# A change to a kernel

A Trainium2 kernel in Tile. Each change is traced through the code before it is run; then its result is given, and at the end why.

## The inputs

From the reference program:

~~~python
kernel_name = 'mk_hybrid_d1_jaxref_r8_c911b9'
~~~

The reference program's inputs, by name, type and shape:

~~~text
L0_attn_a_x: float32 [4, 512, 256]
L0_attn_a_norm_w: float32 [256]
L0_attn_a_in_proj_w: float32 [512, 256]
L0_attn_a_conv_w: float32 [4, 256, 256]
L0_attn_a_conv_b: float32 [256]
L0_attn_a_x_proj_w: float32 [96, 256]
L0_attn_a_dt_proj_w: float32 [256, 64]
L0_attn_a_dt_proj_b: float32 [256]
L0_attn_a_A_log: float32 [256, 16]
L0_attn_a_D: float32 [256]
L0_attn_a_out_proj_w: float32 [256, 256]
L0_attn_b_W_in: float32 [256, 1312]
L0_attn_b_A_log: float32 [64]
L0_attn_b_dt_bias: float32 [64]
L0_attn_b_B_norm_bias: float32 [1, 64]
L0_attn_b_C_norm_bias: float32 [1, 64]
L0_attn_b_W_out: float32 [512, 256]
L0_ffn_router_w: float32 [256, 8]
L0_ffn_router_b: float32 [8]
L0_ffn_expert_w: float32 [8, 256, 256]
L0_ffn_expert_b: float32 [8, 256]
L0_ffn_proj_w: float32 [256, 256]
L0_ffn_proj_b: float32 [256]
L0_ffn_norm_w: float32 [256]
~~~

## The kernel

This version passes the check below. Parts that the changes do not touch are left out, as marked.

~~~python
import math
from contextlib import ExitStack
import concourse.bass as bass
import concourse.tile as tile
from concourse import mybir
# ... lines 6 to 11 stand in the diff
PSUM = bass.MemoryType.PSUM
DRAM = bass.MemoryType.DRAM
P = 128
B, L, D = 4, 512, 256
NT = L // P
KB = D // P
N_STATE, DT_RANK = 16, 64
E = 8
DI, NH, HD, DS = 512, 64, 8, 64
# ... lines 21 to 29 left out
SSD_ROWS = [("dt_bias", NH), ("A_log", NH), ("B_bias", DS), ("C_bias", DS)]
COLS = ["norm_w", "conv_b", "dt_b", "D"]
def bc(ap, axis, n):
    a = ap.unsqueeze(axis)
    shape = list(a.shape)
    shape[axis] = n
    return a.to_broadcast(shape)
def offsets(rows):
    at, out = 0, {}
    for name, n in rows:
        out[name] = (at, at + n)
        at += n
    return out, at
@with_exitstack
def block_kernel(ctx: ExitStack, tc: tile.TileContext, a: dict, out: bass.AP):
    nc = tc.nc
    V, S, G, T = nc.vector, nc.scalar, nc.gpsimd, nc.tensor
# ... lines 47 to 52 stand in the diff
        nc.sync.dma_start(out=xb, in_=a["x"][b].rearrange("(i p) d -> p i d", p=P))
# ... lines 54 to 63 stand in the diff
    G.memset(half_pi, math.pi / 2)
    ones = ctile([P, P], "ones")
    G.memset(ones, 1.0)
    def mask(name, op, base, step, mult):
        m = ctile([P, P], name)
        G.affine_select(
# ... lines 70 to 74 left out
    after = mask("after", ALU.is_gt, 0, -1, 1)
    nxt = mask("nxt", ALU.is_equal, -1, -1, 1)
    wrap = mask("wrap", ALU.is_equal, P - 1, -1, P)
    pref = ctile([P, NT, E], "pref")
    for e in range(E):
        G.memset(pref[:, :, e : e + 1], float(E - e))
# ... lines 81 to 104 stand in the diff
        mv = pool.tile([P, NT, 2], F32, tag="mv", name=f"mv_{name}")
# ... lines 106 to 112 stand in the diff
            V.tensor_scalar(xn[:, i, :], xb[:, i, :], mv[:, i, 0:1], rs[:, i : i + 1], ALU.subtract, ALU.mult)
        return xn
    def turned(pool, psum, src, name, evac):
        t = pool.tile([P, KB, L], F32, tag="turned", name=f"turned_{name}")
        for k in range(KB):
            pt = psum.tile([P, L], F32, tag="mm", name=f"pt_{name}_{k}")
            for i in range(NT):
                T.transpose(pt[:, i * P : (i + 1) * P], src[:, i, k * P : (k + 1) * P], ident)
            evac(k, t[:, k, :], pt)
        return t
    def log1p_exp(pool, shape, relu, mag, name):
        e = pool.tile(shape, F32, tag="sp_e", name=f"sp_e_{name}")
        S.activation(e, mag, AF.Exp, scale=-1.0)
        ln = pool.tile(shape, F32, tag="sp_ln", name=f"sp_ln_{name}")
        S.activation(ln, e, AF.Ln, bias=one)
        d = pool.tile(shape, F32, tag="sp_d", name=f"sp_d_{name}")
        V.tensor_scalar(d, e, 1.0, -1.0, ALU.add, ALU.add)
        V.tensor_tensor(d, e, d, ALU.subtract)
        V.tensor_tensor(ln, ln, d, ALU.add)
        sp = pool.tile(shape, F32, tag="sp", name=f"sp_{name}", bufs=2)
        V.tensor_tensor(sp, relu, ln, ALU.add)
        return sp
# ... lines 135 to 276 stand in the diff
        f = pool.tile([P, NT, E], F32, tag="r_f", name=f"r_f_{name}", bufs=4)
        V.tensor_tensor(f, lg, bc(m, 2, E), ALU.is_equal)
        V.tensor_tensor(f, f, pref, ALU.mult)
        t = pool.tile([P, NT], F32, tag="r_t", name=f"r_t_{name}")
        V.tensor_reduce(t, f, AX.X, ALU.max)
        V.tensor_tensor(f, f, bc(t, 2, E), ALU.is_equal)
        return m, f
    def moe(name, last):
# ... lines 285 to 292 stand in the diff
            def front(b):
                nm = f"{name}{b}"
# ... lines 295 to 324 stand in the diff
                V.tensor_tensor(w2, w2, w1, ALU.mult)
                V.tensor_tensor(f1, f1, bc(w1, 2, E), ALU.mult)
                V.tensor_tensor(f2, f2, bc(w2, 2, E), ALU.mult)
                fw = pool.tile([P, NT, E], F32, tag="fw", name=f"fw_{nm}")
                V.tensor_tensor(fw, f1, f2, ALU.add)
# ... lines 330 to 397 stand in the diff
        nc.sync.dma_start(out=out[b].rearrange("(i p) d -> p i d", p=P), in_=x[b])
    def ssd(w_in, w_out, rows, at):
        with (
            tc.tile_pool(name="s", bufs=1) as pool,
            tc.tile_pool(name="s2", bufs=2) as pool2,
            tc.tile_pool(name="s_ps", bufs=2, space=PSUM) as psum,
            tc.tile_pool(name="s_pd", bufs=2, space=PSUM) as pd_pool,
            tc.tile_pool(name="s_py", bufs=2, space=PSUM) as py_pool,
        ):
            a_row = row(rows, at, "A_log")
            S.activation(a_row, a_row, AF.Exp)
            V.tensor_scalar_mul(a_row, a_row, -1.0)
            bias_bc = rows[:, at["B_bias"][0] : at["C_bias"][1]]
            c_bias = row(rows, at, "C_bias")
            V.tensor_scalar_mul(c_bias, c_bias, DS ** -0.5)
            def front(b):
                xb = x[b]
                nm = f"s{b}"
# ... lines 416 to 422 stand in the diff
                    for c, (lo, n) in enumerate(((0, DI), (DI, DI), (2 * DI, D_REST))):
                        pm = psum.tile([P, L], F32, tag="mm", name=f"pp_{nm}_{i}_{c}")
                        for k in range(KB):
                            T.matmul(
                                pm[:, :n], xt[:, k, i * P : (i + 1) * P], w_in[:, k, lo : lo + n],
                                start=(k == 0), stop=(k == KB - 1),
                            )
                        if c < 2:
                            S.activation((zs, xs)[c][:, i, :], pm, AF.Silu)
# ... lines 432 to 441 left out
                mag, relu, dt = small("mag"), small("relu"), small("dt")
# ... lines 443 to 455 left out
                pa = psum.tile([P, L], F32, tag="mm", name=f"pa_{nm}")
# ... lines 457 to 459 left out
                for i in range(1, NT):
                    lo = i * (DS // 2)
# ... lines 462 to 471 left out
                sin, cos = small("sin", (P, NT, DS // 2)), small("cos", (P, NT, DS // 2))
                S.activation(sin, r.rearrange("p (i j) -> p i j", i=NT), AF.Sin)
                S.activation(r, r, AF.Abs)
                S.activation(cos, r.rearrange("p (i j) -> p i j", i=NT), AF.Sin, bias=half_pi, scale=-1.0)
                yield
                cur = rest[:, :, : 2 * DS]
                wide = (P, NT, 2 * DS)
                sq = small("sq", wide)
# ... lines 480 to 486 stand in the diff
                        V.scalar_tensor_tensor(
                            part, part, rr[:, 2 * i + g : 2 * i + g + 1], bias_bc[:, g * DS : (g + 1) * DS],
                            ALU.mult, ALU.mult,
                        )
                yield
                tcos, tsin, rot = small("tcos", wide), small("tsin", wide), small("rot", wide, 2)
                for dst, by in ((tcos, cos), (tsin, sin)):
                    V.tensor_tensor(
                        dst.rearrange("p i (q j) -> p i q j", q=4), cur.rearrange("p i (q j) -> p i q j", q=4),
# ... lines 496 to 504 left out
                for g, dst in enumerate((bT, cT)):
                    pt = psum.tile([P, L], F32, tag="mm", name=f"pbc_{nm}_{g}")
# ... lines 507 to 509 left out
                pg = psum.tile([P, L], F32, tag="mm", name=f"pg_{nm}")
# ... lines 511 to 522 left out
                pc = psum.tile([P, L], F32, tag="mm", name=f"pcs_{nm}")
# ... lines 524 to 527 left out
                pw = psum.tile([P, L], F32, tag="mm", name=f"ptot_{nm}")
# ... lines 529 to 537 left out
                pn = psum.tile([P, L], F32, tag="mm", name=f"pn_{nm}")
# ... lines 539 to 547 left out
                def spread(t):
                    return bc(t.rearrange("p i h -> p (i h)"), 2, HD)
                xw = pool2.tile([P, NT, DI], F32, tag="xw", name=f"xw_{nm}")
                V.tensor_tensor(per_head(xw), per_head(xs), spread(wt), ALU.mult)
                G.tensor_tensor(per_head(xs), per_head(xs), spread(ld), ALU.mult)
                ss_y = pool2.tile([P, NT], F32, tag="ss_y", name=f"ss_y_{nm}")
                ready[b] = dict(
# ... lines 555 to 561 stand in the diff
                steps = pool2.tile([P, HH, P], F32, tag="steps", name=f"steps_{un}")
                G.affine_select(
                    out=steps, in_=bc(c["d_a"][:, i, h0 : h0 + HH], 2, P), compare_op=ALU.is_ge, fill=0.0,
                    base=0, pattern=[[0, HH], [1, P]], channel_multiplier=-1,
                )
                m = pool2.tile([P, HH, P], F32, tag="m", name=f"m_{un}")
                for q in range(0, HH, 8):
                    pd = pd_pool.tile([P, 8, P], F32, tag="pd", name=f"pd_{un}_{q}")
                    for h in range(0, 8, 4):
                        T.matmul(
                            pd[:, h : h + 4, :].rearrange("p h l -> p (h l)"), after,
                            steps[:, q + h : q + h + 4, :].rearrange("p h l -> p (h l)"),
# ... lines 574 to 581 left out
                    sums[b] = py_pool.tile([P, DI], F32, tag="py", name=f"py_{c['nm']}_{i}")
# ... lines 583 to 587 left out
            def chunk_end(b, i):
                c = ready[b]
                nm, y, state = c["nm"], c["y"], states.get(b)
                V.tensor_tensor(y[:, i, :], y[:, i, :], sums[b], ALU.add)
                if state is not None:
                    po = py_pool.tile([P, DI], F32, tag="py", name=f"po_{nm}_{i}")
                    T.matmul(po, c["cT"][:, i * P : (i + 1) * P], state, start=True, stop=True)
                    off = pool2.tile([P, DI], F32, tag="off", name=f"off_{nm}_{i}")
                    V.tensor_tensor(heads(off), heads(po), bc(c["ends"][:, 0, i, :], 2, HD), ALU.mult)
                    G.tensor_tensor(y[:, i, :], y[:, i, :], off, ALU.add)
                if i < NT - 1:
                    pst = psum.tile([P, L], F32, tag="mm", name=f"pst_{nm}_{i}")
                    xe = pool2.tile([P, DI], F32, tag="xe", name=f"xe_{nm}_{i}")
                    G.tensor_tensor(heads(xe), heads(c["xw"][:, i, :]), bc(c["ends"][:, 1, i, :], 2, HD), ALU.mult)
                    T.matmul(pst[:DS, :], c["rot"][:, i, :DS], xe, start=True, stop=True)
                    new = pool2.tile([DS, DI], F32, tag="state", name=f"state_{nm}_{i}")
                    if state is None:
                        V.tensor_copy(new, pst[:DS, :])
                    else:
                        V.tensor_tensor(heads(new), heads(state), bc(c["total"][:, i, :], 2, HD), ALU.mult)
                        V.tensor_tensor(new, new, pst[:DS, :], ALU.add)
                    states[b] = new
                sqy = pool2.tile([P, DI], F32, tag="off", name=f"sqy_{nm}_{i}")
                S.activation(sqy, y[:, i, :], AF.Square, accum_out=c["ss_y"][:, i : i + 1])
# ... lines 612 to 618 stand in the diff
                    )
                    pt = psum.tile([P, L], F32, tag="mm", name=f"pyt_{nm}_{i}")
                    for k in range(DI // P):
                        ks = slice(k * P, (k + 1) * P)
                        T.transpose(pt[:, ks], y[:, i, ks], ident)
                    yt = pool2.tile([P, DI], F32, tag="off", name=f"yt_{nm}_{i}")
                    V.tensor_copy(yt, pt)
                    po = psum.tile([P, L], F32, tag="mm", name=f"po2_{nm}_{i}")
                    for k in range(DI // P):
# ... lines 628 to 633 left out
            def advance(work):
                if work and next(work[0], "done") == "done":
                    work.pop(0)
            for _ in front(0):
                pass
            late, beside = None, []
            for b in range(B):
                beside = beside + ([front(b + 1)] if b + 1 < B else [])
                for i in range(NT):
                    for h0 in range(0, NH, HH):
# ... lines 644 to 647 left out
                        def late(b=b, i=i, h0=h0, m=m):
# ... lines 649 to 657 left out
                else:
                    beside = [gated(b)]
    mamba()
    with tc.tile_pool(name="s_w", bufs=1) as wp:
        at, n = offsets(SSD_ROWS)
# ... lines 663 to 666 left out
        w_out = wp.tile([P, DI // P, D], F32, tag="w_out", name="w_out")
        nc.sync.dma_start(out=w_out, in_=a["W_out"].rearrange("(k p) f -> p k f", p=P))
        moe("e", False)
        ssd(w_in, w_out, ssd_rows, at)
    moe("f", True)
def _laid_out(i):
    import numpy as np
    a, s, f = ({k[len(p):]: np.asarray(v) for k, v in i.items() if k.startswith(p)}
               for p in ("L0_attn_a_", "L0_attn_b_", "L0_ffn_"))
# ... lines 676 to 682 stand in the diff
        "dt_projT": a["dt_proj_w"].T,
        "A_log": a["A_log"],
        "out_wT": a["out_proj_w"].T,
        "W_in": s["W_in"],
        "W_out": s["W_out"],
        "ssd_rows": np.concatenate(
            [s["dt_bias"], s["A_log"], s["B_norm_bias"].ravel(), s["C_norm_bias"].ravel()]
# ... lines 690 to 709 left out
~~~

## The check

Each version is built for the chip and then run in the instruction-level simulator with its race detector on. The run must end, and the outputs must be finite and agree with the reference within bounds. A version can fail by a data race, a semaphore race, a deadlock, NaN or inf, wrong values, a read of memory that it has not written, or a refusal by the build. The simulator fills memory that was never written with NaN and refuses most reads of bytes that still belong to an earlier tile. Tile gives a tile its slot at its first write; tiles of one tag take their slots in the order in which the code first writes them, while other ready work may be reordered; a deadlock over slots is found when the kernel is built. The race detector takes semaphore waits and drains, with what follows from them, as order. Queue order serves between TensorE's matmuls and transposes, except in the row-tile case below; on another engine it does not order a compute instruction's write after an earlier compute instruction's read, whatever the distance. It also counts as data races, when nothing orders them, two engines on one PSUM bank and 32-partition quadrant, reads included; two matmuls from different row tiles of one tiling mode into one bank and quadrant; and two Pool instructions in which different Q7 cores both read or both write the same 16 partitions, the cores being counted from each operand's start partition. A wait on an engine's compute instruction covers its earlier compute instructions. Most reads of SBUF or PSUM bytes last written under another tensor's name are refused, padding included.

## Change 1, to the kernel above

~~~diff
--- before.py
+++ after.py
@@ -6,6 +6,7 @@
 from concourse._compat import with_exitstack
 from concourse.masks import make_identity
 F32 = mybir.dt.float32
+F32R = mybir.dt.float32r
 AF = mybir.ActivationFunctionType
 ALU = mybir.AluOpType
 AX = mybir.AxisListType
@@ -47,6 +48,8 @@
     const = ctx.enter_context(tc.tile_pool(name="const", bufs=1))
     def ctile(shape, name):
         return const.tile(shape, F32, tag=name, name=name)
+    def ctile_r(shape, name):
+        return const.tile(shape, F32R, tag=name, name=name)
     x = []
     for b in range(B):
         xb = ctile([P, NT, D], f"x{b}")
@@ -54,10 +57,10 @@
         x.append(xb)
     ident = ctile([P, P], "ident")
     make_identity(nc, ident)
-    eps5 = ctile([P, 1], "eps5")
-    G.memset(eps5, 1e-5)
-    eps6 = ctile([P, 1], "eps6")
-    G.memset(eps6, 1e-6)
+    minus_half = ctile([P, 2 * NT], "minus_half")
+    G.memset(minus_half, -0.5)
+    euler = ctile([P, NT], "euler")
+    G.memset(euler, math.e)
     one = ctile([P, 1], "one")
     G.memset(one, 1.0)
     half_pi = ctile([P, 1], "half_pi")
@@ -81,24 +84,37 @@
     moe_at, moe_n = offsets(MOE_ROWS)
     moe_rows = ctile([P, moe_n], "moe_rows")
     nc.scalar.dma_start(out=moe_rows, in_=a["moe_rows"].partition_broadcast(P))
-    router_w = ctile([P, KB, E], "router_w")
-    nc.scalar.dma_start(out=router_w, in_=a["router_w"].rearrange("(k p) e -> p k e", p=P))
-    expert_w = ctile([P, KB, E, D], "expert_w")
-    proj_w = ctile([P, KB, D], "proj_w")
-    def load_moe():
+    router_w = ctile_r([P, KB, 2, E], "router_w")
+    expert_h = ctile_r([P, KB, E, D], "expert_h")
+    expert_l = ctile_r([P, KB, E, D], "expert_l")
+    proj_h = ctile_r([P, KB, D], "proj_h")
+    proj_l = ctile_r([P, KB, D], "proj_l")
+    def split(hi, lo, src, low):
+        S.copy(hi, src)
+        low.tensor_tensor(lo, src, hi.bitcast(F32), ALU.subtract)
+    def load_moe(pool):
+        r = pool.tile([P, KB, E], F32, tag="raw_r", name="raw_router")
+        nc.scalar.dma_start(out=r, in_=a["router_w"].rearrange("(k p) e -> p k e", p=P))
+        split(router_w[:, :, 0, :], router_w[:, :, 1, :], r, G)
         for k in range(KB):
-            nc.scalar.dma_start(
-                out=expert_w[:, k], in_=a["expert_w"][:, k * P : (k + 1) * P, :].rearrange("e p f -> p e f")
-            )
-        nc.scalar.dma_start(out=proj_w, in_=a["proj_w"].rearrange("(k p) f -> p k f", p=P))
+            for h in range(2):
+                es = slice(h * E // 2, (h + 1) * E // 2)
+                r = pool.tile([P, E // 2, D], F32, tag="raw", name=f"raw_expert_{k}_{h}")
+                nc.scalar.dma_start(
+                    out=r, in_=a["expert_w"][es, k * P : (k + 1) * P, :].rearrange("e p f -> p e f")
+                )
+                split(expert_h[:, k, es], expert_l[:, k, es], r, G)
+        r = pool.tile([P, KB, D], F32, tag="raw_p", name="raw_proj")
+        nc.scalar.dma_start(out=r, in_=a["proj_w"].rearrange("(k p) f -> p k f", p=P))
+        split(proj_h, proj_l, r, G)
     def row(rows, at, name):
         lo, hi = at[name]
         return rows[:, lo:hi]
     def inv_sqrt(pool, src, n, name, scale, eps):
         sd = pool.tile([P, n], F32, tag="sd", name=f"sd_{name}")
-        S.activation(sd, src, AF.Sqrt, bias=eps, scale=scale)
+        V.tensor_scalar(sd, src, scale, eps, ALU.mult, ALU.add)
         rs = pool.tile([P, n], F32, tag="rs", name=f"rs_{name}", bufs=4)
-        V.reciprocal(rs, sd)
+        G.tensor_tensor(rs, sd, minus_half[:, :n], ALU.pow)
         return rs
     def moments(pool, xb, name):
         st = pool.tile([P, NT, 6], F32, tag="st", name=f"st_{name}")
@@ -106,7 +122,7 @@
         for i in range(NT):
             V.bn_stats(st[:, i, :], xb[:, i, :])
             V.bn_aggr(mv[:, i, :], st[:, i, :])
-        return mv, inv_sqrt(pool, mv[:, :, 1], NT, name, 1.0, eps5)
+        return mv, inv_sqrt(pool, mv[:, :, 1], NT, name, 1.0, 1e-5)
     def normed(pool, xb, mv, rs, tag, name):
         xn = pool.tile([P, NT, D], F32, tag=tag, name=f"{tag}_{name}")
         for i in range(NT):
@@ -135,142 +151,205 @@
     def mamba():
         with (
             tc.tile_pool(name="m_w", bufs=1) as wp,
-            tc.tile_pool(name="m", bufs=1) as pool,
-            tc.tile_pool(name="m2", bufs=2) as pool2,
-            tc.tile_pool(name="m_dram", bufs=2, space=DRAM) as dram,
-            tc.tile_pool(name="m_ps", bufs=6, space=PSUM) as psum,
-            tc.tile_pool(name="m_acc", bufs=1, space=PSUM) as acc,
+            tc.tile_pool(name="m_ps", bufs=2, space=PSUM) as psum,
         ):
-            def wtile(shape, name):
-                return wp.tile(shape, F32, tag=name, name=name)
-            in_w = wtile([P, KB, 2 * D], "in_w")
-            nc.sync.dma_start(out=in_w, in_=a["in_wT"].rearrange("(k p) f -> p k f", p=P))
+            def wtile(shape, name, dtype=F32):
+                return wp.tile(shape, dtype, tag=name, name=name)
+            conv_h = wtile([P, KB, 4, D], "conv_h", F32R)
+            conv_l = wtile([P, KB, 4, D], "conv_l", F32R)
+            zw_h = wtile([P, KB, D], "zw_h", F32R)
+            zw_l = wtile([P, KB, D], "zw_l", F32R)
             cols = wtile([P, len(COLS), KB], "cols")
             nc.scalar.dma_start(out=cols, in_=a["cols"])
-            conv_w = wtile([P, 4, KB, D], "conv_w")
-            for t in range(4):
-                nc.sync.dma_start(out=conv_w[:, t], in_=a["conv_w"][t].rearrange("(k p) o -> p k o", p=P))
             xp_w = wtile([P, KB, DT_RANK + 2 * N_STATE], "xp_w")
-            nc.scalar.dma_start(out=xp_w, in_=a["x_projT"].rearrange("(k p) r -> p k r", p=P))
             dt_w = wtile([DT_RANK, D], "dt_w")
-            nc.scalar.dma_start(out=dt_w, in_=a["dt_projT"])
             a_neg = wtile([P, KB, N_STATE], "a_neg")
-            nc.scalar.dma_start(out=a_neg, in_=a["A_log"].rearrange("(k p) n -> p k n", p=P))
             out_w = wtile([P, KB, D], "out_w")
-            nc.scalar.dma_start(out=out_w, in_=a["out_wT"].rearrange("(k p) f -> p k f", p=P))
-            load_moe()
-            S.activation(a_neg, a_neg, AF.Exp)
-            V.tensor_scalar_mul(a_neg, a_neg, -1.0)
             def col(name, k):
                 return cols[:, COLS.index(name), k : k + 1]
-            def front(b):
-                xb = x[b]
-                mv, rs = moments(pool2, xb, f"m{b}")
-                ms = pool2.tile([P, NT], F32, tag="ms", name=f"ms_{b}")
-                V.tensor_tensor(ms, mv[:, :, 1], rs, ALU.mult)
-                V.tensor_tensor(ms, ms, rs, ALU.mult)
-                rs2 = inv_sqrt(pool2, ms, NT, f"m2{b}", 1.0, eps5)
-                V.tensor_tensor(rs2, rs2, rs, ALU.mult)
-                hn = normed(pool, xb, mv, rs2, "hn", f"m{b}")
-                xn = normed(pool, xb, mv, rs, "xn", f"m{b}")
-                G.tensor_tensor(xb, xb, xn, ALU.add)
-                ht = turned(
-                    pool, psum, hn, f"m{b}",
-                    lambda k, dst, src: S.activation(dst, src, AF.Copy, scale=col("norm_w", k)),
-                )
-                xc = pool2.tile([P, KB, L + 3], F32, tag="xc", name=f"xc_{b}")
-                G.memset(xc[:, :, 0:3], 0.0)
-                zs = pool2.tile([P, KB, L], F32, tag="zs", name=f"zs_{b}")
-                for f in range(2 * KB):
-                    pm = psum.tile([P, L], F32, tag="mm", name=f"pin_{b}_{f}")
+            with tc.tile_pool(name="m_raw", bufs=1) as raw, tc.tile_pool(name="m_fuse", bufs=1, space=PSUM) as fuse:
+                in_x = raw.tile([P, KB, D], F32, tag="in_x", name="in_x")
+                nc.sync.dma_start(out=in_x, in_=a["in_x"].rearrange("(k p) d -> p k d", p=P))
+                conv_w = raw.tile([P, KB, 4, D], F32, tag="conv_w", name="conv_w")
+                for k in range(KB):
+                    nc.scalar.dma_start(
+                        out=conv_w[:, k], in_=a["conv_w"][:, k * P : (k + 1) * P, :].rearrange("t p o -> p t o")
+                    )
+                zw = raw.tile([P, KB, D], F32, tag="zw", name="zw")
+                nc.sync.dma_start(out=zw, in_=a["in_zT"].rearrange("(k p) f -> p k f", p=P))
+                nc.scalar.dma_start(out=xp_w, in_=a["x_projT"].rearrange("(k p) r -> p k r", p=P))
+                nc.sync.dma_start(out=dt_w, in_=a["dt_projT"])
+                nc.sync.dma_start(out=a_neg, in_=a["A_log"].rearrange("(k p) n -> p k n", p=P))
+                nc.scalar.dma_start(out=out_w, in_=a["out_wT"].rearrange("(k p) f -> p k f", p=P))
+                for k in range(KB):
+                    V.tensor_scalar_mul(zw[:, k, :], zw[:, k, :], col("norm_w", k))
+                split(zw_h, zw_l, zw, V)
+                both = raw.tile([P, KB, 4, D], F32, tag="both", name="both")
+                for d in range(KB):
+                    for t in range(0, 4, 2):
+                        pf = fuse.tile([P, 2 * D], F32, tag=f"pf{d}{t}", name=f"pf_{d}_{t}")
+                        for k in range(KB):
+                            T.matmul(
+                                pf, in_x[:, k, d * P : (d + 1) * P],
+                                conv_w[:, k, t : t + 2, :].rearrange("p t o -> p (t o)"),
+                                start=(k == 0), stop=(k == KB - 1),
+                            )
+                        dst = both[:, d, t : t + 2, :]
+                        V.tensor_scalar_mul(dst.rearrange("p t o -> p (t o)"), pf, col("norm_w", d))
+                        split(conv_h[:, d, t : t + 2, :], conv_l[:, d, t : t + 2, :], dst, V)
+                S.activation(a_neg, a_neg, AF.Exp)
+                V.tensor_scalar_mul(a_neg, a_neg, -1.0)
+            ctx2 = ExitStack()
+            with ctx2:
+                enter = ctx2.enter_context
+                pool = enter(tc.tile_pool(name="m", bufs=1))
+                pool2 = enter(tc.tile_pool(name="m2", bufs=2))
+                dram = enter(tc.tile_pool(name="m_dram", bufs=2, space=DRAM))
+                once = enter(tc.tile_pool(name="m_once", bufs=1, space=PSUM))
+                dap = enter(tc.tile_pool(name="m_da", bufs=2, space=PSUM))
+                mamba_body(col, conv_h, conv_l, zw_h, zw_l, xp_w, dt_w, a_neg, out_w, pool, pool2, dram, psum, once, dap)
+    def mamba_body(col, conv_h, conv_l, zw_h, zw_l, xp_w, dt_w, a_neg, out_w, pool, pool2, dram, psum, once, dap):
+        PAD = 4
+        made = {}
+        def front(b):
+            xb = x[b]
+            mv, rs = moments(pool2, xb, f"m{b}")
+            ms = pool2.tile([P, NT], F32, tag="ms", name=f"ms_{b}")
+            V.tensor_tensor(ms, mv[:, :, 1], rs, ALU.mult)
+            V.tensor_tensor(ms, ms, rs, ALU.mult)
+            rs2 = inv_sqrt(pool2, ms, NT, f"m2{b}", 1.0, 1e-5)
+            V.tensor_tensor(rs2, rs2, rs, ALU.mult)
+            hn = normed(pool, xb, mv, rs2, "hn", f"m{b}")
+            up = pool2.tile([P, NT], F32, tag="up", name=f"up_{b}")
+            V.tensor_scalar_add(up, rs, 1.0)
+            sh = pool2.tile([P, NT], F32, tag="sh", name=f"sh_{b}")
+            V.scalar_tensor_tensor(sh, mv[:, :, 0], -1.0, rs, ALU.mult, ALU.mult)
+            for i in range(NT):
+                G.tensor_scalar(xb[:, i, :], xb[:, i, :], up[:, i : i + 1], sh[:, i : i + 1], ALU.mult, ALU.add)
+            yield
+            hh = pool.tile([P, KB, PAD + L], F32R, tag="hh", name=f"hh_{b}")
+            hl = pool.tile([P, KB, PAD + L], F32R, tag="hl", name=f"hl_{b}")
+            for t in (hh, hl):
+                V.memset(t[:, :, :PAD].bitcast(F32), 0.0)
+            for k in range(KB):
+                pt = psum.tile([P, L], F32, tag="mm", name=f"pt_m{b}_{k}")
+                for i in range(NT):
+                    T.transpose(pt[:, i * P : (i + 1) * P], hn[:, i, k * P : (k + 1) * P], ident)
+                S.copy(hh[:, k, PAD:], pt)
+                V.tensor_tensor(hl[:, k, PAD:], pt, hh[:, k, PAD:].bitcast(F32), ALU.subtract)
+            yield
+            xs = pool2.tile([P, KB, L], F32, tag="xs", name=f"xs_{b}")
+            for o in range(KB):
+                pm = psum.tile([P, L], F32, tag="mm", name=f"pconv_{b}_{o}")
+                os = slice(o * P, (o + 1) * P)
+                for t in range(4):
+                    at = slice(t + PAD - 3, t + PAD - 3 + L)
+                    for k in range(KB):
+                        T.matmul(pm, conv_h[:, k, t, os], hh[:, k, at], start=(t == 0 and k == 0), stop=False)
+                        T.matmul(pm, conv_h[:, k, t, os], hl[:, k, at], start=False, stop=False)
+                        T.matmul(
+                            pm, conv_l[:, k, t, os], hh[:, k, at], start=False, stop=(t == 3 and k == KB - 1)
+                        )
+                    if t == 1:
+                        yield
+                S.activation(xs[:, o, :], pm, AF.Silu, bias=col("conv_b", o))
+                yield
+            zs = pool2.tile([P, KB, L], F32, tag="zs", name=f"zs_{b}")
+            for f in range(KB):
+                pm = psum.tile([P, L], F32, tag="mm", name=f"pz_{b}_{f}")
+                fs = slice(f * P, (f + 1) * P)
+                for k in range(KB):
+                    T.matmul(pm, zw_h[:, k, fs], hh[:, k, PAD:], start=(k == 0), stop=False)
+                    T.matmul(pm, zw_h[:, k, fs], hl[:, k, PAD:], start=False, stop=False)
+                    T.matmul(pm, zw_l[:, k, fs], hh[:, k, PAD:], start=False, stop=(k == KB - 1))
+                S.activation(zs[:, f, :], pm, AF.Silu)
+            yield
+            n_dbc = DT_RANK + 2 * N_STATE
+            pm = psum.tile([P, L], F32, tag="mm", name=f"pxp_{b}")
+            for k in range(KB):
+                T.matmul(pm[:n_dbc, :], xp_w[:, k, :], xs[:, k, :], start=(k == 0), stop=(k == KB - 1))
+            dbc = pool2.tile([n_dbc, L], F32, tag="dbc", name=f"dbc_{b}")
+            S.copy(dbc, pm[:n_dbc, :])
+            rows = dram.tile([2 * N_STATE, L], F32, tag="rows", name=f"rows_{b}")
+            nc.sync.dma_start(out=rows, in_=dbc[DT_RANK:, :])
+            yield
+            e = pool.tile([P, KB, L], F32, tag="sp_e", name=f"sp_e_m{b}")
+            relu = pool.tile([P, KB, L], F32, tag="relu", name=f"relu_{b}")
+            for k in range(KB):
+                pm = psum.tile([P, L], F32, tag="mm", name=f"pdt_{b}_{k}")
+                T.matmul(pm, dt_w[:, k * P : (k + 1) * P], dbc[:DT_RANK, :], start=True, stop=True)
+                S.activation(e[:, k, :], pm, AF.Abs, bias=col("dt_b", k))
+                S.activation(relu[:, k, :], pm, AF.Relu, bias=col("dt_b", k))
+            yield
+            delta = pool2.tile([P, KB, L], F32, tag="delta", name=f"delta_{b}")
+            d = pool.tile([P, KB, L], F32, tag="sp_d", name=f"sp_d_m{b}")
+            S.activation(e, e, AF.Exp, scale=-1.0)
+            S.activation(delta, e, AF.Ln, bias=one)
+            for k in range(KB):
+                G.tensor_scalar(d[:, k, :], e[:, k, :], 1.0, -1.0, ALU.add, ALU.add)
+                G.tensor_tensor(d[:, k, :], e[:, k, :], d[:, k, :], ALU.subtract)
+                V.tensor_tensor(delta[:, k, :], delta[:, k, :], relu[:, k, :], ALU.add)
+                V.tensor_tensor(delta[:, k, :], delta[:, k, :], d[:, k, :], ALU.add)
+            made[b] = xs, zs, rows, delta
+        def back(b, xs, zs, ys):
+            yz = pool.tile([P, KB, L], F32, tag="yz", name=f"yz_{b}")
+            for k in range(KB):
+                V.scalar_tensor_tensor(yz[:, k, :], xs[:, k, :], col("D", k), ys[k], ALU.mult, ALU.add)
+                G.tensor_tensor(yz[:, k, :], yz[:, k, :], zs[:, k, :], ALU.mult)
+            yield
+            for i in range(0, NT, 2):
+                po = psum.tile([P, L], F32, tag="mm", name=f"pout_{b}_{i}")
+                for j in range(2):
                     for k in range(KB):
                         T.matmul(
-                            pm, in_w[:, k, f * P : (f + 1) * P], ht[:, k, :], start=(k == 0), stop=(k == KB - 1)
-                        )
-                    if f < KB:
-                        V.tensor_copy(xc[:, f, 3:], pm)
-                    else:
-                        S.activation(zs[:, f - KB, :], pm, AF.Silu)
-                xs = pool2.tile([P, KB, L], F32, tag="xs", name=f"xs_{b}")
-                for o in range(KB):
-                    pm = psum.tile([P, L], F32, tag="mm", name=f"pconv_{b}_{o}")
-                    for t in range(4):
-                        for k in range(KB):
-                            T.matmul(
-                                pm,
-                                conv_w[:, t, k, o * P : (o + 1) * P],
-                                xc[:, k, t : t + L],
-                                start=(t == 0 and k == 0),
-                                stop=(t == 3 and k == KB - 1),
-                            )
-                    S.activation(xs[:, o, :], pm, AF.Silu, bias=col("conv_b", o))
-                pm = psum.tile([P, L], F32, tag="mm", name=f"pxp_{b}")
-                n_dbc = DT_RANK + 2 * N_STATE
-                for k in range(KB):
-                    T.matmul(pm[:n_dbc, :], xp_w[:, k, :], xs[:, k, :], start=(k == 0), stop=(k == KB - 1))
-                dbc = pool2.tile([n_dbc, L], F32, tag="dbc", name=f"dbc_{b}")
-                V.tensor_copy(dbc, pm[:n_dbc, :])
-                rows = dram.tile([2 * N_STATE, L], F32, tag="rows", name=f"rows_{b}")
-                nc.sync.dma_start(out=rows, in_=dbc[DT_RANK:, :])
-                mag = pool.tile([P, KB, L], F32, tag="mag", name=f"mag_{b}")
-                relu = pool.tile([P, KB, L], F32, tag="relu", name=f"relu_{b}")
-                for k in range(KB):
-                    pm = psum.tile([P, L], F32, tag="mm", name=f"pdt_{b}_{k}")
-                    T.matmul(pm, dt_w[:, k * P : (k + 1) * P], dbc[:DT_RANK, :], start=True, stop=True)
-                    S.activation(mag[:, k, :], pm, AF.Abs, bias=col("dt_b", k))
-                    V.tensor_scalar(relu[:, k, :], pm, col("dt_b", k), 0.0, ALU.add, ALU.max)
-                delta = log1p_exp(pool, [P, KB, L], relu, mag, f"m{b}")
-                u = pool2.tile([P, KB, L], F32, tag="u", name=f"u_{b}")
-                G.tensor_tensor(u, delta, xs, ALU.mult)
-                return xs, zs, rows, delta, u
-            NG, NS = 4, 2
-            ready = front(0)
-            for b in range(B):
-                xb = x[b]
-                xs, zs, rows, delta, u = ready
-                ys = [acc.tile([P, L], F32, tag=f"ys{k}", name=f"ys_{b}_{k}") for k in range(KB)]
-                for g in range(N_STATE // NG):
-                    bb = pool2.tile([P, NG, L], F32, tag="bb", name=f"bb_{b}_{g}")
-                    cb = pool2.tile([P, NG, L], F32, tag="cb", name=f"cb_{b}_{g}")
-                    for dst, at in ((bb, g * NG), (cb, N_STATE + g * NG)):
-                        nc.sync.dma_start(
-                            out=dst.rearrange("p n t -> p (n t)"),
-                            in_=rows[at : at + NG, :].rearrange("n t -> (n t)").partition_broadcast(P),
-                        )
-                    if g == 1 and b + 1 < B:
-                        ready = front(b + 1)
-                    for k in range(KB):
-                        for s in range(0, NG, NS):
-                            n0 = g * NG + s
-                            nm = f"{b}_{k}_{n0}"
-                            da = pool2.tile([P, NS, L], F32, tag="da", name=f"da_{nm}")
-                            bx = pool2.tile([P, NS, L], F32, tag="bx", name=f"bx_{nm}")
-                            hs = pool2.tile([P, NS, L], F32, tag="hs", name=f"hs_{nm}", bufs=3)
-                            V.tensor_tensor(bx, bb[:, s : s + NS, :], bc(u[:, k, :], 1, NS), ALU.mult)
-                            for j in range(NS):
-                                S.activation(
-                                    da[:, j, :], delta[:, k, :], AF.Exp, scale=a_neg[:, k, n0 + j : n0 + j + 1]
-                                )
-                                V.tensor_tensor_scan(
-                                    hs[:, j, :], da[:, j, :], bx[:, j, :], 0.0, ALU.mult, ALU.add
-                                )
-                            G.tensor_tensor(hs, hs, cb[:, s : s + NS, :], ALU.mult)
-                            for j in range(NS):
-                                T.matmul(
-                                    ys[k], ident, hs[:, j, :], start=(n0 + j == 0), stop=(n0 + j == N_STATE - 1)
-                                )
-                yz = pool.tile([P, KB, L], F32, tag="yz", name=f"yz_{b}")
-                for k in range(KB):
-                    V.scalar_tensor_tensor(yz[:, k, :], xs[:, k, :], col("D", k), ys[k], ALU.mult, ALU.add)
-                G.tensor_tensor(yz, yz, zs, ALU.mult)
-                for i in range(NT):
-                    po = psum.tile([P, L], F32, tag="mm", name=f"pout_{b}_{i}")
-                    for k in range(KB):
-                        T.matmul(
-                            po[:, :D], yz[:, k, i * P : (i + 1) * P], out_w[:, k, :],
+                            po[:, j * D : (j + 1) * D], yz[:, k, (i + j) * P : (i + j + 1) * P], out_w[:, k, :],
                             start=(k == 0), stop=(k == KB - 1),
                         )
-                    V.tensor_tensor(xb[:, i, :], xb[:, i, :], po[:, :D], ALU.add)
+                xi = x[b][:, i : i + 2, :].rearrange("p i d -> p (i d)")
+                V.tensor_tensor(xi, xi, po, ALU.add)
+                yield
+        def advance(work):
+            if work and next(work[0], "done") == "done":
+                work.pop(0)
+        NG = 2
+        for _ in front(0):
+            pass
+        load_moe(pool)
+        beside = []
+        for b in range(B):
+            xs, zs, rows, delta = made.pop(b)
+            if b + 1 < B:
+                beside.append(front(b + 1))
+            ys = [once.tile([P, L], F32, tag=f"ys{k}", name=f"ys_{b}_{k}") for k in range(KB)]
+            u = [once.tile([P, L], F32, tag=f"u{k}", name=f"u_{b}_{k}") for k in range(KB)]
+            for k in range(KB):
+                V.tensor_tensor(u[k], delta[:, k, :], xs[:, k, :], ALU.mult)
+            for n0 in range(0, N_STATE, NG):
+                bb = pool2.tile([P, NG, L], F32, tag="bb", name=f"bb_{b}_{n0}")
+                cb = pool2.tile([P, NG, L], F32, tag="cb", name=f"cb_{b}_{n0}")
+                for dst, at in ((bb, n0), (cb, N_STATE + n0)):
+                    nc.sync.dma_start(
+                        out=dst.rearrange("p n t -> p (n t)"),
+                        in_=rows[at : at + NG, :].rearrange("n t -> (n t)").partition_broadcast(P),
+                    )
+                for k in range(KB):
+                    nm = f"{b}_{k}_{n0}"
+                    bx = pool2.tile([P, NG, L], F32, tag="bx", name=f"bx_{nm}")
+                    hs = pool2.tile([P, NG, L], F32, tag="hs", name=f"hs_{nm}", bufs=4)
+                    V.tensor_tensor(bx, bb, bc(u[k], 1, NG), ALU.mult)
+                    for j in range(NG):
+                        da = dap.tile([P, L], F32, tag="da", name=f"da_{nm}_{j}")
+                        S.activation(da, delta[:, k, :], AF.Exp, scale=a_neg[:, k, n0 + j : n0 + j + 1])
+                        V.tensor_tensor_scan(hs[:, j, :], da, bx[:, j, :], 0.0, ALU.mult, ALU.add)
+                    G.tensor_tensor(hs, hs, cb, ALU.mult)
+                    for j in range(NG):
+                        T.matmul(ys[k], ident, hs[:, j, :], start=(n0 + j == 0), stop=(n0 + j == N_STATE - 1))
+                    advance(beside)
+            while beside:
+                advance(beside)
+            beside.append(back(b, xs, zs, ys))
+        while beside:
+            advance(beside)
     def first_max(pool, lg, name):
         m = pool.tile([P, NT], F32, tag="r_m", name=f"r_m_{name}", bufs=4)
         V.tensor_reduce(m, lg, AX.X, ALU.max)
@@ -285,8 +364,7 @@
         with (
             tc.tile_pool(name=f"{name}", bufs=2) as pool,
             tc.tile_pool(name=f"{name}_ps", bufs=3, space=PSUM) as psum,
-            tc.tile_pool(name=f"{name}_ph", bufs=3, space=PSUM) as ph_pool,
-            tc.tile_pool(name=f"{name}_pj", bufs=2, space=PSUM) as pj_pool,
+            tc.tile_pool(name=f"{name}_ph", bufs=5, space=PSUM) as ph_pool,
         ):
             norm_w = row(moe_rows, moe_at, "norm_w")
             expert_b = row(moe_rows, moe_at, "expert_b")
@@ -295,30 +373,41 @@
                 xb = x[b]
                 mv, rs = moments(pool, xb, nm)
                 xn = normed(pool, xb, mv, rs, "xn", nm)
-                xt = turned(pool, psum, xn, nm, lambda k, dst, src: S.copy(dst, src))
+                xh = pool.tile([P, KB, L], F32R, tag="xh", name=f"xh_{nm}")
+                xl = pool.tile([P, KB, L], F32R, tag="xl", name=f"xl_{nm}")
+                for k in range(KB):
+                    pt = psum.tile([P, L], F32, tag="mm", name=f"pt_{nm}_{k}")
+                    for i in range(NT):
+                        T.transpose(pt[:, i * P : (i + 1) * P], xn[:, i, k * P : (k + 1) * P], ident)
+                    S.copy(xh[:, k, :], pt)
+                    V.tensor_tensor(xl[:, k, :], pt, xh[:, k, :].bitcast(F32), ALU.subtract)
                 xnb = pool.tile([P, NT, D], F32, tag="xnb", name=f"xnb_{nm}")
                 G.tensor_tensor(xnb, xn, bc(row(moe_rows, moe_at, "proj_b"), 1, NT), ALU.add)
-                return xt, xnb
-            def route(b, xt):
+                return xh, xl, xnb
+            def route(b, xh, xl):
                 nm = f"{name}{b}"
                 pl = psum.tile([P, L], F32, tag="mm", name=f"pl_{nm}")
+                plv = pl[:, : NT * 2 * E].rearrange("p (i c e) -> p i c e", c=2, e=E)
                 for i in range(NT):
                     for k in range(KB):
                         T.matmul(
-                            pl[:, i * E : (i + 1) * E], xt[:, k, i * P : (i + 1) * P], router_w[:, k, :],
-                            start=(k == 0), stop=(k == KB - 1),
+                            plv[:, i].rearrange("p c e -> p (c e)"), xh[:, k, i * P : (i + 1) * P],
+                            router_w[:, k].rearrange("p c e -> p (c e)"), start=(k == 0), stop=False,
+                        )
+                    for k in range(KB):
+                        T.matmul(
+                            plv[:, i, 0, :], xl[:, k, i * P : (i + 1) * P], router_w[:, k, 0, :],
+                            start=False, stop=(k == KB - 1),
                         )
                 lg = pool.tile([P, NT, E], F32, tag="lg", name=f"lg_{nm}")
-                V.tensor_tensor(
-                    lg, pl[:, : NT * E].rearrange("p (i e) -> p i e", e=E),
-                    bc(row(moe_rows, moe_at, "router_b"), 1, NT), ALU.add,
-                )
+                V.tensor_tensor(lg, plv[:, :, 1, :], bc(row(moe_rows, moe_at, "router_b"), 1, NT), ALU.add)
+                V.tensor_tensor(lg, plv[:, :, 0, :], lg, ALU.add)
                 m1, f1 = first_max(pool, lg, f"{nm}_1")
                 V.scalar_tensor_tensor(lg, f1, -BIG, lg, ALU.mult, ALU.add)
                 m2, f2 = first_max(pool, lg, f"{nm}_2")
                 w2 = pool.tile([P, NT], F32, tag="w2", name=f"w2_{nm}")
                 V.tensor_tensor(w2, m2, m1, ALU.subtract)
-                S.activation(w2, w2, AF.Exp)
+                G.tensor_tensor(w2, euler, w2, ALU.pow)
                 w1 = pool.tile([P, NT], F32, tag="w1", name=f"w1_{nm}")
                 V.tensor_scalar_add(w1, w2, 1.0)
                 V.reciprocal(w1, w1)
@@ -330,68 +419,81 @@
                 y = pool.tile([P, NT, D], F32, tag="y", name=f"y_{nm}")
                 ss = pool.tile([P, NT], F32, tag="ss", name=f"ss_{nm}")
                 return fw, y, ss
-            def experts(b, i, xt, fw):
+            def experts(b, i, xh, xl, fw):
                 nm = f"{name}{b}"
                 cm = pool.tile([P, D], F32, tag="cm", name=f"cm_{nm}_{i}")
+                c2 = pool.tile([P, 2 * D], F32, tag="c2", name=f"c2_{nm}_{i}")
+                ts = slice(i * P, (i + 1) * P)
                 for e in range(0, E, 2):
                     ph = ph_pool.tile([P, 2 * D], F32, tag="ph", name=f"ph_{nm}_{i}_{e}")
                     for k in range(KB):
-                        T.matmul(
-                            ph, xt[:, k, i * P : (i + 1) * P],
-                            expert_w[:, k, e : e + 2, :].rearrange("p e f -> p (e f)"),
-                            start=(k == 0), stop=(k == KB - 1),
-                        )
-                    hb = pool.tile([P, 2 * D], F32, tag="hb", name=f"hb_{nm}_{i}_{e}", bufs=3)
+                        w_hi = expert_h[:, k, e : e + 2, :].rearrange("p e f -> p (e f)")
+                        w_lo = expert_l[:, k, e : e + 2, :].rearrange("p e f -> p (e f)")
+                        T.matmul(ph, xh[:, k, ts], w_hi, start=(k == 0), stop=False)
+                        T.matmul(ph, xh[:, k, ts], w_lo, start=False, stop=False)
+                        T.matmul(ph, xl[:, k, ts], w_hi, start=False, stop=(k == KB - 1))
+                    hb = pool.tile([P, 2 * D], F32, tag="hb", name=f"hb_{nm}_{i}_{e}", bufs=4)
                     V.tensor_tensor(hb, ph, expert_b[:, e * D : (e + 2) * D], ALU.add)
                     S.activation(hb, hb, AF.Silu)
+                    on_pool = e in (0, 4)
                     for j in range(2):
                         w = fw[:, i, e + j : e + j + 1]
                         h = hb[:, j * D : (j + 1) * D]
-                        if e + j == 0:
+                        if on_pool:
+                            S.activation(c2[:, j * D : (j + 1) * D] if e == 0 else h, h, AF.Copy, scale=w)
+                        elif e + j == 2:
                             V.tensor_scalar_mul(cm, h, w)
                         else:
                             V.scalar_tensor_tensor(cm, h, w, cm, ALU.mult, ALU.add)
-                return cm
-            def project(b, i, cm, xnb, y, ss):
+                    if on_pool and e > 0:
+                        G.tensor_tensor(c2, c2, hb, ALU.add)
+                return cm, c2
+            def project(b, i, cm, c2, xnb, y, ss):
                 nm = f"{name}{b}"
                 pt = psum.tile([P, L], F32, tag="mm", name=f"pc_{nm}_{i}")
+                for j in range(2):
+                    V.tensor_tensor(cm, cm, c2[:, j * D : (j + 1) * D], ALU.add)
                 for k in range(KB):
                     T.transpose(pt[:, k * P : (k + 1) * P], cm[:, k * P : (k + 1) * P], ident)
-                ct = pool.tile([P, D], F32, tag="ct", name=f"ct_{nm}_{i}")
-                S.copy(ct, pt[:, :D])
-                pj = pj_pool.tile([P, L], F32, tag="pj", name=f"pj_{nm}_{i}")
+                ch = pool.tile([P, D], F32R, tag="ch", name=f"ch_{nm}_{i}")
+                S.copy(ch, pt[:, :D])
+                cl = pool.tile([P, D], F32R, tag="cl", name=f"cl_{nm}_{i}")
+                V.tensor_tensor(cl, pt[:, :D], ch.bitcast(F32), ALU.subtract)
+                pj = psum.tile([P, L], F32, tag="mm", name=f"pj_{nm}_{i}")
                 for k in range(KB):
-                    T.matmul(
-                        pj[:, :D], ct[:, k * P : (k + 1) * P], proj_w[:, k, :],
-                        start=(k == 0), stop=(k == KB - 1),
-                    )
+                    ks = slice(k * P, (k + 1) * P)
+                    T.matmul(pj[:, :D], ch[:, ks], proj_h[:, k, :], start=(k == 0), stop=False)
+                    T.matmul(pj[:, :D], ch[:, ks], proj_l[:, k, :], start=False, stop=False)
+                    T.matmul(pj[:, :D], cl[:, ks], proj_h[:, k, :], start=False, stop=(k == KB - 1))
                 V.tensor_tensor(y[:, i, :], pj[:, :D], xnb[:, i, :], ALU.add)
                 sq = pool.tile([P, D], F32, tag="sq", name=f"sq_{nm}_{i}")
                 S.activation(sq, y[:, i, :], AF.Square, accum_out=ss[:, i : i + 1])
             def finish(b, y, ss):
                 nm = f"{name}{b}"
-                ry = inv_sqrt(pool, ss, NT, f"y{nm}", 1.0 / D, eps6)
+                ry = inv_sqrt(pool, ss, NT, f"y{nm}", 1.0 / D, 1e-6)
                 for i in range(NT):
                     V.scalar_tensor_tensor(y[:, i, :], y[:, i, :], ry[:, i : i + 1], norm_w, ALU.mult, ALU.mult)
                 G.tensor_tensor(x[b], x[b], y, ALU.add)
                 if last:
                     store(b)
             ahead = front(0)
-            routed = route(0, ahead[0])
+            routed = route(0, *ahead[:2])
             late = []
             for b in range(B):
-                (xt, xnb), (fw, y, ss) = ahead, routed
+                (xh, xl, xnb), (fw, y, ss) = ahead, routed
                 for i in range(NT):
-                    cm = experts(b, i, xt, fw)
+                    cm, c2 = experts(b, i, xh, xl, fw)
                     for step in late:
                         step()
-                    late = [lambda b=b, i=i, cm=cm, xnb=xnb, y=y, ss=ss: project(b, i, cm, xnb, y, ss)]
+                    late = [
+                        lambda b=b, i=i, cm=cm, c2=c2, xnb=xnb, y=y, ss=ss: project(b, i, cm, c2, xnb, y, ss)
+                    ]
                     if i == NT - 1:
                         late.append(lambda b=b, y=y, ss=ss: finish(b, y, ss))
                     elif b + 1 < B and i == 1:
                         ahead = front(b + 1)
                     elif b + 1 < B and i == 2:
-                        routed = route(b + 1, ahead[0])
+                        routed = route(b + 1, *ahead[:2])
             for step in late:
                 step()
     def store(b):
@@ -416,7 +518,7 @@
                 mv, rs = moments(pool2, xb, nm)
                 xn = normed(pool, xb, mv, rs, "xn", nm)
                 xt = turned(pool, psum, xn, nm, lambda k, dst, src: V.tensor_copy(dst, src))
-                zs = pool2.tile([P, NT, DI], F32, tag="zs", name=f"zs_{nm}")
+                zs = pool.tile([P, NT, DI], F32, tag="zs", name=f"zs_{nm}")
                 xs = pool2.tile([P, NT, DI], F32, tag="xs", name=f"xs_{nm}")
                 rest = pool.tile([P, NT, D_REST], F32, tag="rest", name=f"rest_{nm}")
                 for i in range(NT):
@@ -480,7 +582,7 @@
                 G.tensor_tensor(sq, cur, cur, ALU.mult)
                 ss = small("ss", (P, 2 * NT))
                 V.tensor_reduce(ss, sq.rearrange("p i (g n) -> p (i g) n", g=2), AX.X, ALU.add)
-                rr = inv_sqrt(pool2, ss, 2 * NT, f"bc{nm}", 1.0 / DS, eps6)
+                rr = inv_sqrt(pool2, ss, 2 * NT, f"bc{nm}", 1.0 / DS, 1e-6)
                 for i in range(NT):
                     for g in range(2):
                         part = cur[:, i, g * DS : (g + 1) * DS]
@@ -555,7 +657,7 @@
                     nm=nm, zs=zs, y=xs, xw=xw, d_a=d_a, rot=rot, cT=cT, gm=gm, ends=ends, total=total, ss_y=ss_y
                 )
             ready, states, sums = {}, {}, {}
-            HH = 16
+            HH = 8
             def decayed(b, i, h0):
                 c = ready[b]
                 un = f"{c['nm']}_{i}_{h0}"
@@ -612,7 +714,7 @@
             def gated(b):
                 c = ready[b]
                 nm, y = c["nm"], c["y"]
-                ry = inv_sqrt(pool2, c["ss_y"], NT, f"y{nm}", 1.0 / DI, eps6)
+                ry = inv_sqrt(pool2, c["ss_y"], NT, f"y{nm}", 1.0 / DI, 1e-6)
                 for i in range(NT):
                     V.scalar_tensor_tensor(
                         y[:, i, :], y[:, i, :], ry[:, i : i + 1], c["zs"][:, i, :], ALU.mult, ALU.mult
@@ -676,7 +778,8 @@
     cols = [a["norm_w"], a["conv_b"], a["dt_proj_b"], a["D"]]
     laid = {
         "x": a["x"],
-        "in_wT": a["in_proj_w"].T,
+        "in_x": a["in_proj_w"][:D],
+        "in_zT": a["in_proj_w"][D:].T,
         "conv_w": a["conv_w"],
         "cols": np.stack([c.reshape(KB, P).T for c in cols], axis=1),
         "x_projT": a["x_proj_w"].T,
~~~

### Trace

**Step 1. The hunks in order.**
- `F32R` and `ctile_r` are added.
- `eps5`/`eps6` give way to `minus_half` [P, 8] and `euler` [P, 4].
- Expert, projection and router weights become hi/lo F32R pairs, filled by `split` from raw tiles.
- `inv_sqrt` becomes a Vector multiply-add and a Pool `pow`.
- Mamba folds the x half of the input projection into `conv_h`/`conv_l` through fuse PSUM tiles. `front` and `back` become generators. `ys`, `u` and `da` live in PSUM.
- `moe` has psum 3 and ph 5, three-term matmuls, and `c2` beside `cm`.
- `ssd`: `zs` moves from `pool2` (2 slots) to `pool` (1 slot), `HH` goes 16 to 8, and eps is passed as a number.
- `laid` splits the input projection into `in_x` and `in_zT`.

**Step 2. Constants and `inv_sqrt`.** `V.tensor_scalar(sd, src, scale, eps, mult, add)` gives src·scale+eps, and `pow` with -0.5 gives its inverse root. The widest n is 2·NT = 8, equal to the width of `minus_half`. `G.tensor_tensor` has only SBUF operands here. `euler` ** (m2-m1) is the exponential wanted. Both constants are memset before use, and no printed line still names `eps5` or `eps6`.

**Step 3. `split` and the weights.** `S.copy(hi, src)` writes F32R and `low` subtracts hi from src. In `load_moe`, `low` is Pool and the sources are SBUF tiles; h=0 covers experts 0..3 and h=1 covers 4..7. "raw" has one slot and four tiles, each read only by its own split, so the slot rotates. The raw DMA destinations are F32, so there is no cast on the scalar queue.

**Step 4. PSUM banks.** While fusing: psum 2 plus pf00, pf02, pf10, pf12 is 6. In the body: psum 2, ys0, ys1, u0, u1, da 2 is 8. `moe` is 3+5 = 8. `ssd` is 2+2+2 = 6. No Pool instruction names `ys`, `u`, `da` or `pt`. `V.tensor_tensor(bx, bb, bc(u[k], 1, NG))` has one PSUM input, and so has the scan (`da`). In `route`, `lg` comes from two instructions with one PSUM input each, which respects the one-tensor limit the Trainium skill's PSUM page gives.

**Step 5. Fused convolution.** The fused weight is the sum over channels c of in_x[c, d]·conv_w[t][c, o]. The stationary operand is `in_x[:, k, d*P:(d+1)*P]`, giving rows d and columns (t, o), scaled by `norm_w` of d. For t=0 the moving slice starts at column 1 of a 4-column pad, that is three zeros and then data; for t=3 it starts at 4. This matches the old `xc[:, k, t:t+L]` with its 3-column pad. The pads of `hh` and `hl` are memset through `bitcast(F32)` under the same tile name. Whether the builder objects to an F32-typed write feeding an F32R matmul, the Trainium skill does not say.

**Step 6. The residual.** x·(1+rs) + (-mean·rs) equals x + (x-mean)·rs. `normed` reads `xb` before Pool overwrites it in code order, and the dependency is tracked.

**Step 7. Can `ys` with one slot deadlock in mamba?** At b=1, n0=0, k=0 the matmul into ys0 of b=1 is written before `advance(beside)` starts `back(0)`, which reads ys0 of b=0. The read needs only `yz`, `xs` and `cols`; `yz_0` is the first tile of its tag. For later b, `yz` waits on the previous output matmuls, traced before. The read does not depend on the new `ys`, so it can be scheduled ahead and the slot comes free. `xs` and `zs` there have two slots: `back(b)` stands before `front(b+2)` in `beside`. Nothing closes a circle.

**Step 8. PSUM accumulation in `route`.** For block i, k=0 with start clears the bank's bits and overwrites 16 columns; k=1 adds, then the lo terms add to columns c=0. Block i+1 starts only after block i is complete, so cleared bits cost nothing. Both halves of `back`'s `po` behave likewise.

**Step 9. `moe`.** `c2` is filled at e=0 (both halves), `cm` starts at e+j=2, and e=4 adds `hb` to `c2` on Pool. `project` adds both halves of `c2` into `cm`. All eight experts count once. mm order runs pc_i, pj_i, each evacuated from earlier data, with three slots.

**Step 10. `zs` with one slot in `ssd`.** The question is whether anything reads zs of b after the first write of zs of b+1 in code order. `ready[b]` keeps `zs=zs`, and `gated(b)` reads `c["zs"][:, i, :]`. For b + 1 < B, `gated(b)` is created only by `beside = [gated(b)]` after b's loops. `decayed(b+1, ...)` needs `ready[b+1]`, set at the end of `front(b+1)`, and the assignment replaces the list, so `front(b+1)` has been traced by then. Lines 644-657 are partly unseen, but this ordering follows from the printed ones. The first write of zs for s1 therefore needs the slot of s0, whose release needs the reads in `gated(0)`.

**Step 11. Could `gated(0)` be scheduled ahead, as `back` was in step 7?** It starts with `inv_sqrt(pool2, ...)`, tag "sd". In code order its tile follows `sd_bcs1` of `front(1)`. That one needs `ss`, from `sq`, from `cur` = `rest` of s1, for all four i. The `rest` blocks pass through tag "mm" with 2 slots:
- i=0: pp_s1_0_0 is filled, but its Silu into zs waits, so one slot is held. pp_s1_0_1 goes to `xs` (pool2, free), and pp_s1_0_2 goes to `rest`.
- i=1: pp_s1_1_0 also waits on zs. Both slots are held.
- pp_s1_1_1 and pp_s1_1_2 never get a slot, so `rest` never completes.

So `sd_bcs1` is not written, `sd_ys0` may not precede it, `gated(0)` never reads zs of s0, and zs of s1 never gets its slot. Later "mm" tiles such as pst of s0 queue behind as well. Reordering ready work does not cut the circle. In the passing code `zs` had two slots, and `gated(b)` stands before `front(b+2)` in the list.

**Step 12. The rest.** `HH = 8`: `range(0, 8, 8)` gives one `pd` group and NH/HH = 8 trips. SBUF: the const pair adds about 18 KiB, while `ssd` gives back 8 for zs, 8 for `steps` and 8 for `m`. `in_x` keeps [channel, d], the stationary layout of step 5.

**Step 13. Weighing.** The slot cycle of steps 10 and 11 holds on every schedule and would be found when the kernel is built. The F32-typed pad memset is only a possible build objection. The forecast is a deadlock over the single `zs` slot in `ssd`.

Verdict before the run: it deadlocks (chance of passing: 6 in 100).

### Result

The version deadlocked.

~~~text
DeadlockException: Deadlock detected!
Tile zs_s1_3595 (needed by I-3601, InstActivation from kernel.py::533) is waiting for a slot of tag 'zs' of pool 's' (bufs=1); all of that tag's slots are held by zs_s0_3389.
Tile xe_s0_2_4179 (needed by I-4180, InstTensorTensor from kernel.py::703) is waiting for a slot of tag 'xe' of pool 's2' (bufs=2); all of that tag's slots are held by xe_s0_0_3862, xe_s0_1_4035.
Tile pp_s1_1_1_3614 (needed by I-3615, InstMatmult from kernel.py::528) is waiting for a slot of tag 'mm' of pool 's_ps' (bufs=2); all of that tag's slots are held by pp_s1_0_0_3598, pp_s1_1_0_3610.
Tile m_s0_2_16_4062 (needed by I-4066, InstActivation from kernel.py::678) is waiting for a slot of tag 'm' of pool 's2' (bufs=2); all of that tag's slots are held by m_s0_2_0_4014, m_s0_2_8_4045.
Tile pd_s0_2_32_0_4095 (needed by I-4096, InstMatmult from kernel.py::673) is waiting for a slot of tag 'pd' of pool 's_pd' (bufs=2); all of that tag's slots are held by pd_s0_2_16_0_4063, pd_s0_2_24_0_4079.
Tile steps_s0_2_48_4124 (needed by I-4125, InstTensorScalarAffineSelect from kernel.py::665) is waiting for a slot of tag 'steps' of pool 's2' (bufs=2); all of that tag's slots are held by steps_s0_2_32_4092, steps_s0_2_40_4108.
If the tiles on a line above must be live at the same time, raise bufs= for their tag or give some of them another tag.
  line 809, in kernel: with tile.TileContext(nc) as tc:
~~~

## Trying a fix

Steps 10 and 11 found it: `zs_s1` waits for the one slot of `s` held by `zs_s0`, while `pp_s1_0_0` and `pp_s1_1_0` hold both `mm` slots, so `gated(0)` never frees it. A repair gives `zs` two slots again; one slot for `steps` pays for the space.

~~~diff
--- before.py
+++ after.py
@@ -519,5 +519,5 @@
                 xn = normed(pool, xb, mv, rs, "xn", nm)
                 xt = turned(pool, psum, xn, nm, lambda k, dst, src: V.tensor_copy(dst, src))
-                zs = pool.tile([P, NT, DI], F32, tag="zs", name=f"zs_{nm}")
+                zs = pool2.tile([P, NT, DI], F32, tag="zs", name=f"zs_{nm}")
                 xs = pool2.tile([P, NT, DI], F32, tag="xs", name=f"xs_{nm}")
                 rest = pool.tile([P, NT, D_REST], F32, tag="rest", name=f"rest_{nm}")
@@ -662,5 +662,5 @@
                 c = ready[b]
                 un = f"{c['nm']}_{i}_{h0}"
-                steps = pool2.tile([P, HH, P], F32, tag="steps", name=f"steps_{un}")
+                steps = pool.tile([P, HH, P], F32, tag="steps", name=f"steps_{un}")
                 G.affine_select(
                     out=steps, in_=bc(c["d_a"][:, i, h0 : h0 + HH], 2, P), compare_op=ALU.is_ge, fill=0.0,
~~~

With two slots `zs_s1` no longer waits for `gated(0)`, and `gated(0)` precedes `front(2)`. Against the passing kernel, constants add about 18 KiB and `HH = 8` saves 16; one `steps` slot saves 4 more, so `ssd` should fit. The printed reads of `steps` are matmuls traced before its next write. A hidden objection to the F32R tiles or a wrong value remains possible, but a pass is likelier. Chance of passing: 77 in 100.

The patched version passed the check.

The run confirms that the two hunks together build and pass, F32R tiles included; the patched version was not run on a chip. The patch cures the fault for the check. It gives up the change's single `zs` slot, and with one `steps` slot Pool can no longer fill the next tile while matmuls read the last. The hunks were not run apart, so it is not proven that the space for `zs` required the `steps` hunk.

## Why change 1 failed

The rule that decides is that a tag's tiles are first written in code order, and a slot returns only after its tile's last reader. The check's text states the order. Before the change `zs` had two slots in `pool2`, and `gated(b)` stands before `front(b+2)` in `beside`, so the last reader was always traced before the write that needed its slot.

On a chip. The build stops while the instructions are being ordered, so no program exists and nothing reaches a chip.

The trace in hindsight. The forecast was right, and steps 10 and 11 decided it. Step 11 leaned first on tag `sd`; the printed waits bear more on its second path, `pst` behind `mm`, which shows through `xe`. Step 4 miscounts the `ssd` banks: a `pd` tile of [P, 8, P] F32 is 4 KiB per partition, two banks, so the pools take 2+4+2 = 8 banks and not 6. That still fits the eight banks, so the verdict does not change. Step 10 touched left-out lines but rested on printed ones. For the check, step 5's doubt about the F32-typed pad memset is settled by the patched version, which keeps that line, as is step 7's single-slot `ys`.

To carry over. When a tag loses a slot in software-pipelined code, find the last reader of the tile that must give up its slot and ask whether the first write that needs the slot is traced before it. If it is, follow what the blocked write holds up, here the shared PSUM tag `mm`, to see whether that reader can still be reached.
